# Rebalancing the weight absolute-sum tiles between the KV, Q and Wo phases, with the matching move of the first threshold and small reorderings around the FFN start and the w2 loads

A Trainium2 kernel in raw Bass for eight cores, reviewed for correctness before it was run.

## The reference

~~~python
import numpy as np
import jax
import jax.numpy as jnp
def _softmax(x, axis=-1):
    return jax.nn.softmax(x, axis=axis)
def _gelu(x):
    return jax.nn.gelu(x, approximate=True)
def _silu(x):
    return jax.nn.silu(x)
def _sigmoid(x):
    return jax.nn.sigmoid(x)
def _layernorm(x, axis=-1, eps=1e-5):
    m = jnp.mean(x, axis=axis, keepdims=True)
    v = jnp.var(x, axis=axis, keepdims=True)
    return (x - m) / jnp.sqrt(v + eps)
def _scatter_add(tgt, idx, src, axis=0):
    return tgt.at[idx].add(src)
def _segment_sum(src, seg, n):
    return jax.ops.segment_sum(src, seg, n)
kernel_name = 'mk_seq_postln_d1_jaxref_2048_ff2b0a'
def setup_inputs(seed: int = 0):
    np.random.seed(seed)
    _w = jnp.asarray
    def _L0_attn_setup():
        import jax, jax.numpy as jnp
        import numpy as np
        H = 16
        KVH = 4
        D = 128
        HID = 2048
        EPS = 1e-06
        GROUPS = H // KVH
        def elu_plus_one(x):
            return jax.nn.elu(x) + 1.0
        def _repeat_kv(x, b, s):
            x = x.reshape(b, s, KVH, 1, D)
            x = jnp.broadcast_to(x, (b, s, KVH, GROUPS, D))
            return x.reshape(b, s, H * D)
        def _split_heads(x, b, s, nh):
            return x.reshape(b, s, nh, D).transpose(0, 2, 1, 3)
        key = jax.random.key(seed)
        ks = jax.random.split(key, 8)
        s = 0.02
        return {'hidden_states': jax.random.normal(ks[0], (2, 4096, HID), jnp.float32), 'Wq': jax.random.normal(ks[1], (H * D, HID), jnp.float32) * s, 'bq': jnp.zeros((H * D,), jnp.float32), 'Wk': jax.random.normal(ks[2], (KVH * D, HID), jnp.float32) * s, 'bk': jnp.zeros((KVH * D,), jnp.float32), 'Wv': jax.random.normal(ks[3], (KVH * D, HID), jnp.float32) * s, 'bv': jnp.zeros((KVH * D,), jnp.float32), 'Wo': jax.random.normal(ks[4], (HID, H * D), jnp.float32) * s}
    _L0_attn_in = _L0_attn_setup()
    def _L0_ffn_setup():
        import jax, jax.numpy as jnp
        import numpy as np
        D_MODEL = 2048
        D_FF = 8192
        def absmean_quant(w):
            scale = jnp.mean(jnp.abs(w))
            mask = (jnp.abs(w) >= scale * 0.7).astype(w.dtype)
            return jnp.sign(w) * mask
        key = jax.random.key(seed)
        k_x, k_w1, k_w2 = jax.random.split(key, 3)
        x = jax.random.normal(k_x, (4, 4096, D_MODEL), dtype=jnp.float32)
        w1 = jax.random.normal(k_w1, (D_FF, D_MODEL), dtype=jnp.float32)
        b1 = jnp.zeros((D_FF,), dtype=jnp.float32)
        w2 = jax.random.normal(k_w2, (D_MODEL, D_FF), dtype=jnp.float32)
        b2 = jnp.zeros((D_MODEL,), dtype=jnp.float32)
        return {'x': x, 'w1': w1, 'b1': b1, 'w2': w2, 'b2': b2}
    _L0_ffn_in = _L0_ffn_setup()
    _d = {
        "L0_attn_hidden_states": _L0_attn_in["hidden_states"],
        "L0_attn_Wq": _L0_attn_in["Wq"],
        "L0_attn_bq": _L0_attn_in["bq"],
        "L0_attn_Wk": _L0_attn_in["Wk"],
        "L0_attn_bk": _L0_attn_in["bk"],
        "L0_attn_Wv": _L0_attn_in["Wv"],
        "L0_attn_bv": _L0_attn_in["bv"],
        "L0_attn_Wo": _L0_attn_in["Wo"],
        "L0_ffn_w1": _L0_ffn_in["w1"],
        "L0_ffn_b1": _L0_ffn_in["b1"],
        "L0_ffn_w2": _L0_ffn_in["w2"],
        "L0_ffn_b2": _L0_ffn_in["b2"],
    }
    _x0 = _d["L0_attn_hidden_states"]
    _d["L0_attn_hidden_states"] = jax.random.normal(jax.random.fold_in(jax.random.key(seed), 1), (4, 4096, 2048), dtype=_x0.dtype)
    del _x0
    return _d
def reference(L0_attn_hidden_states, L0_attn_Wq, L0_attn_bq, L0_attn_Wk, L0_attn_bk, L0_attn_Wv, L0_attn_bv, L0_attn_Wo, L0_ffn_w1, L0_ffn_b1, L0_ffn_w2, L0_ffn_b2):
    def _L0_attn_ref(hidden_states, Wq, bq, Wk, bk, Wv, bv, Wo):
        import jax, jax.numpy as jnp
        import numpy as np
        H = 16
        KVH = 4
        D = 128
        HID = 2048
        EPS = 1e-06
        GROUPS = H // KVH
        def elu_plus_one(x):
            return jax.nn.elu(x) + 1.0
        def _repeat_kv(x, b, s):
            x = x.reshape(b, s, KVH, 1, D)
            x = jnp.broadcast_to(x, (b, s, KVH, GROUPS, D))
            return x.reshape(b, s, H * D)
        def _split_heads(x, b, s, nh):
            return x.reshape(b, s, nh, D).transpose(0, 2, 1, 3)
        b, s, _ = hidden_states.shape
        q = hidden_states @ Wq.T + bq
        k = hidden_states @ Wk.T + bk
        v = hidden_states @ Wv.T + bv
        k = _repeat_kv(k, b, s)
        v = _repeat_kv(v, b, s)
        q = _split_heads(q, b, s, H)
        k = _split_heads(k, b, s, H)
        v = _split_heads(v, b, s, H)
        sq = elu_plus_one(q)
        sk = elu_plus_one(k)
        kv = jnp.einsum('bhsd,bhse->bhde', sk, v)
        qkv = jnp.einsum('bhsd,bhde->bhse', sq, kv)
        k_sum = sk.sum(axis=2)
        norm = jnp.einsum('bhsd,bhd->bhs', sq, k_sum)
        attn = qkv / (norm[..., None] + EPS)
        attn = attn.transpose(0, 2, 1, 3).reshape(b, s, H * D)
        return attn @ Wo.T
    def _L0_ffn_ref(x, w1, b1, w2, b2):
        import jax, jax.numpy as jnp
        import numpy as np
        D_MODEL = 2048
        D_FF = 8192
        def absmean_quant(w):
            scale = jnp.mean(jnp.abs(w))
            mask = (jnp.abs(w) >= scale * 0.7).astype(w.dtype)
            return jnp.sign(w) * mask
        w1_q = absmean_quant(w1)
        w2_q = absmean_quant(w2)
        h = jnp.einsum('bsd,fd->bsf', x, w1_q) + b1
        h = jax.nn.gelu(h, approximate=False)
        out = jnp.einsum('bsf,df->bsd', h, w2_q) + b2
        return out
    x = L0_attn_hidden_states
    x = _layernorm(x + _L0_attn_ref(x, L0_attn_Wq, L0_attn_bq, L0_attn_Wk, L0_attn_bk, L0_attn_Wv, L0_attn_bv, L0_attn_Wo), axis=-1)
    x = _layernorm(x + _L0_ffn_ref(x, L0_ffn_w1, L0_ffn_b1, L0_ffn_w2, L0_ffn_b2), axis=-1)
    return x
~~~

## The kernel before

This version passed the check below.

Parts that the change does not touch are left out, as marked.

~~~python
import contextlib
import numpy as np
import concourse.bass as bass
import concourse.mybir as mybir
from concourse.bass_utils import run_bass_kernel_spmd
F32 = mybir.dt.float32
BF16 = mybir.dt.bfloat16
FP8 = mybir.dt.float8e4
AF = mybir.ActivationFunctionType
ALU = mybir.AluOpType
EPS_ATTN = 1e-6
EPS_LN = 1e-5
CBAR = float(np.float32(0.7978845608))
K2048 = CBAR * 2048.0
C24 = float(2.0 ** -24)
C07 = float(np.float32(0.7))
KB = 1024
NSC = 32
NCH = 16
NFC = 64
W_KV0 = 8
NW_KV = 26
NW_Q = 32
NW_WO = 16
NW_ATT = NW_KV + NW_Q
NW_FULL = NW_ATT + NW_WO
NW_HALF = 2 * (128 - NW_FULL)
NW_ALL = NW_FULL + NW_HALF
NW_COL2 = NW_ALL - 64
NU = 64
NU_CL = 4
THR2_QUAD = 38
def w_behind_kv(sc):
    a, n = sc - W_KV0, NSC - W_KV0
    return range(NW_KV * a // n, NW_KV * (a + 1) // n) if a >= 0 else range(0)
def w_behind_q(n):
    return range(NW_KV + n // 2, NW_KV + (n + 1) // 2)
def w_behind_wo(i):
    a = NW_ATT + i // 3
    return range(a, a + 1) if i % 3 == 0 and i < 3 * NW_WO else range(0)
def w_behind_u(u):
    n = THR2_QUAD - 2
    return range(NW_HALF * min(u, n) // n, NW_HALF * min(u + 1, n) // n)
def w_slot(i):
    return i % 2 if i < NW_ATT else (i - NW_ATT) % 3
QORD = [(ic, t) for ic in range(13) for t in range(4)]
QORD += [(ic, t) for t in range(4) for ic in range(13, 16)]
ITEMS = [(0, 0), (0, 1), (1, 0), (1, 1), (0, 2), (0, 3), (1, 2), (1, 3)]
ITEMS += [(c, g) for c in range(2, NCH) for g in range(4)]
LAST = {c: ITEMS.index((c, 3)) for c in range(NCH)}
ENDS = {i: c for c, i in LAST.items()}
WO_BANK = [7, 1, 2, 0]
CL_BANK = [[3, 1, 2, 0], [4, 7, 5, 6], [0, 1, 2, 3], [4, 5, 6, 7]]
F2_BANK = [[4, 5, 6, 7], [0, 1, 2, 3]]
THR1_ITEM = 30
W1_PRE = 4
PRE_ITEM = [48, 52, 56, 60]
PRE2_QUAD = [40, 43, 46, 49, 52, 55, 58]
LN_FIRST = 4
W2_PRE = 7
def build_nc():
    nc = bass.Bass("TRN2", target_bir_lowering=False)
    es = contextlib.ExitStack()
    def din(name, shape):
        return nc.dram_tensor(name, shape, F32, kind="ExternalInput").ap()
    xb = din("xb", [8, 4, 128, 2048])
    xres = din("xres", [16, 128, 2048])
    wkh = din("wkh", [4, 128, 2048])
    wvh = din("wvh", [4, 128, 2048])
    wqh = din("wqh", [16, 128, 2048])
    woh = din("woh", [2, 8, 128, 2048])
    w1h = din("w1h", [64, 128, 2048])
    w2h = din("w2h", [4, 16, 128, 2048])
    bq = din("bq", [128, 16])
    bk = din("bk", [128, 512])
    bv = din("bv", [128, 512])
    b1 = din("b1", [128, 64])
    b2 = din("b2", [128, 2048])
    out = nc.dram_tensor("out", [2048, 2048], F32, kind="ExternalOutput").ap()
    x1s = nc.dram_tensor("x1s", [16, 128, 2048], F32, kind="Internal").ap()
    hd = nc.dram_tensor("hd", [2, 2, 128, 64 * 512], BF16, kind="Internal").ap()
    zs = nc.dram_tensor("zs", [16, 128, 2048], F32, kind="Internal").ap()
    w2qd = nc.dram_tensor("w2qd", [4, 128, 64 * 512], FP8, kind="Internal").ap()
    R1 = nc.alloc_sbuf_tensor("R1", [128, 32768], BF16)
    R3 = nc.alloc_sbuf_tensor("R3", [128, 32768], BF16)
    RW = nc.alloc_sbuf_tensor("RW", [128, 16384], BF16)
    MA = nc.alloc_sbuf_tensor("MA", [128, 4096], F32)
    MB = nc.alloc_sbuf_tensor("MB", [128, 4096], F32)
    MC = nc.alloc_sbuf_tensor("MC", [128, 3072], F32)
    r1, r1f = R1.ap(), R1.bitcast(F32).ap()
    r3, r3f, r38 = R3.ap(), R3.bitcast(F32).ap(), R3.bitcast(FP8).ap()
    rw, rwf, rw8 = RW.ap(), RW.bitcast(F32).ap(), RW.bitcast(FP8).ap()
    maf, mab = MA.ap(), MA.bitcast(BF16).ap()
    mbf, mbb, mb8 = MB.ap(), MB.bitcast(BF16).ap(), MB.bitcast(FP8).ap()
    mcf, mcb, mc8 = MC.ap(), MC.bitcast(BF16).ap(), MC.bitcast(FP8).ap()
    ident = nc.alloc_sbuf_tensor("ident", [128, 128], BF16).ap()
    kvsb = nc.alloc_sbuf_tensor("kvsb", [128, 512], BF16).ap()
    ksrep = nc.alloc_sbuf_tensor("ksrep", [128, 512], BF16).ap()
    bq_sb = nc.alloc_sbuf_tensor("bq_sb", [128, 16], F32).ap()
    bq1_sb = nc.alloc_sbuf_tensor("bq1_sb", [128, 16], F32).ap()
    b1_sb = nc.alloc_sbuf_tensor("b1_sb", [128, 64], F32).ap()
    stats = nc.alloc_sbuf_tensor("stats", [128, 8 * 24], F32).ap()
    mv = nc.alloc_sbuf_tensor("mv", [128, 16], F32).ap()
    lnv = nc.alloc_sbuf_tensor("lnv", [128, 8], F32).ap()
    rstd = nc.alloc_sbuf_tensor("rstd", [128, 8], F32).ap()
    thr = nc.alloc_sbuf_tensor("thr", [128, 8], F32).ap()
    c_none = nc.alloc_sbuf_tensor("c_none", [128, 1], F32).ap()
    c_eps_at = nc.alloc_sbuf_tensor("c_eps_at", [128, 1], F32).ap()
    c_eps_ln = nc.alloc_sbuf_tensor("c_eps_ln", [128, 1], F32).ap()
    PBt = [nc.alloc_psum_tensor(f"PB{i}", [128, 512], F32) for i in range(8)]
    PB = [t.ap() for t in PBt]
    PBb = [t.bitcast(BF16).ap() for t in PBt]
    def x_oth(blk, dc):
        return r3[:, blk * 8192 + dc * 512: blk * 8192 + (dc + 1) * 512]
    def x_own(t, dc):
        return r1[:, t * 8192 + dc * 512: t * 8192 + (dc + 1) * 512]
    def x_quarter(blk, q):
        base = r3 if blk < 4 else r1
        o = (blk % 4) * 8192 + q * 2048
        return base[:, o:o + 2048]
    def wk_sb(dc):
        return rw[:, dc * 512:(dc + 1) * 512]
    def wv_sb(dc):
        return rw[:, 8192 + dc * 512: 8192 + (dc + 1) * 512]
    def stage(j):
        return maf[:, j * 2048:(j + 1) * 2048] if j < 2 else mbf[:, 0:2048]
    def wq_sb(ic):
        o = (ic % 3) * 2048
        return mbb[:, o:o + 2048]
    bk1bc, bvbc = mbf[:, 2048:2560], mbf[:, 2560:3072]
# ... lines 131 to 184 left out
    def w2q_sb(s, g, q):
        if s == 0 and g == 0 and q < W2_PRE:
            o = 2 * q * KB if q < 4 else (2 + 2 * q) * KB
            return mb8[:, o:o + 2 * KB]
# ... lines 189 to 228 left out
    def sem(name):
        return es.enter_context(nc.semaphore(name))
# ... lines 231 to 279 left out
    N_THR = [0, 5, 11]
    N_W = [16 * (1 + sum(w_slot(b) == w_slot(i) for b in range(i))) for i in range(NW_FULL)]
    W_PREV = [max([b for b in range(i) if w_slot(b) == w_slot(i)], default=-1) for i in range(NW_FULL)]
    W_LAST = [max(b for b in range(NW_FULL) if w_slot(b) == j) for j in range(3)]
    N_ST = [sum(w_slot(b) == j for b in range(NW_FULL)) for j in range(3)]
# ... lines 285 to 291 left out
    def w2_stage(r):
        if r < W2_PRE:
            return w2_slot7
        j = (r - W2_PRE) % 3
        return maf[:, j * 2048:(j + 1) * 2048] if j < 2 else mcf[:, 0:2048]
    def w2_signal(r):
        return d_s7 if r < W2_PRE else (d_st[0], d_st[1], d_mc)[(r - W2_PRE) % 3]
    def w2_load_no(r):
        if r < W2_PRE:
            return 16 * (r + 1)
        j = (r - W2_PRE) % 3
        return 16 * ((N_ST[j] + 32 if j < 2 else 0) + (r - W2_PRE) // 3 + 1)
    def n_zst(i):
        return 16 * (i // 2 + 1)
    def sync_program(e):
        e.dma_start(out=bk1bc, in_=bk).then_inc(d_bk, 16)
        e.dma_start(out=bvbc, in_=bv).then_inc(d_bv, 16)
        e.dma_start(out=bq_sb, in_=bq).then_inc(d_bq, 16)
        e.dma_start(out=b1_sb, in_=b1).then_inc(d_b1, 16)
        e.wait_ge(v_sk, 8)
        e.wait_ge(t_kv, 8)
        def load_hid(P, half, a, b, signal):
            e.wait_ge(d_hs[2 * P + half], n_hs((b - 1) // 2))
            e.dma_start(out=hid_rows(a, b, half),
                        in_=hd[P, half, :, a * 512:b * 512]).then_inc(signal, 16)
        def load_w(i):
            if W_PREV[i] >= 0:
                e.wait_ge(a_abs, W_PREV[i] + 1)
            e.dma_start(out=stage(w_slot(i)), in_=w_tile(i)).then_inc(d_st[w_slot(i)], 16)
        for i in range(NW_ATT):
            load_w(i)
        e.wait_ge(t_q, 61)
        e.dma_start(out=yslot(0), in_=xres[0]).then_inc(d_yi[0], 16)
        e.dma_start(out=yslot(1), in_=xres[1]).then_inc(d_yi[1], 16)
        load_w(NW_ATT)
        load_w(NW_ATT + 1)
        e.wait_ge(t_q, 64)
        e.dma_start(out=yslot(2), in_=xres[2]).then_inc(d_yi[2], 16)
        e.dma_start(out=b2bc, in_=b2).then_inc(d_b2, 16)
        for i in range(NW_ATT + 2, NW_FULL):
            load_w(i)
        def load_w1(k):
            if k >= 2:
                e.wait_ge(v_w1, k - 1)
            else:
                e.wait_ge(a_abs, W_LAST[k] + 1)
            e.dma_start(out=stage(k % 2), in_=w1h[k]).then_inc(d_st[k % 2], 16)
        def load_half(u):
            if u < 2:
                e.wait_ge(a_abs, NW_FULL)
            elif u == 2:
                e.wait_ge(t_tr, 2 * NCH)
            else:
                e.wait_ge(a_abs, NW_FULL + u - 2)
            e.dma_start(out=stage_half(u), in_=w_half(u)).then_inc(d_h[u % 3], 16)
        for k in range(5):
            load_w1(k)
        for h in range(3):
            load_half(h)
        def load_w2(r):
            if r == 0:
                e.wait_ge(d_x1[2], 16 * 5)
            elif r < W2_PRE or r >= W2_PRE + 3:
                e.wait_ge(v_w2, r if r < W2_PRE else r - 2)
            elif r < W2_PRE + 2:
                e.wait_ge(v_w1, 63 + r - W2_PRE)
            else:
                e.wait_ge(t_m, n_m(63, M3))
                e.wait_ge(p_q, n_qs(31, Q2))
            e.dma_start(out=w2_stage(r), in_=w2h[r // 16, r % 16]).then_inc(w2_signal(r), 16)
        for u in range(NU):
            for h in w_behind_u(u - 1) if u >= 1 else ():
                if h + 3 < NW_HALF:
                    load_half(h + 3)
            if u + 2 in PRE2_QUAD:
                load_w2(PRE2_QUAD.index(u + 2))
            if 5 + u < NFC and u >= 1:
                load_w1(4 + u)
        load_w1(NFC - 1)
        load_w2(W2_PRE)
        load_w2(W2_PRE + 1)
        e.wait_ge(v_w2, W2_PRE)
        load_hid(0, 0, 0, 12, d_ha[0])
        e.wait_ge(t_m, n_m(62, M3))
        load_hid(0, 0, 12, 36, d_ha[1])
        e.wait_ge(t_m, n_m(63, M3))
        load_w2(W2_PRE + 2)
        load_hid(0, 0, 36, 60, d_ha[2])
        for r in range(W2_PRE + 3, 15):
            load_w2(r)
        e.wait_ge(d_hs[2], n_hs(31))
        e.wait_ge(d_hs[3], n_hs(31))
        load_hid(0, 0, 60, 64, d_ha[3])
        e.wait_ge(v_q, n_q(63, VC22))
        e.wait_ge(a_h, n_h(63, H22))
        e.wait_ge(d_hs[1], n_hs(31))
        for i in range(4):
            load_hid(0, 1, 16 * i, 16 * i + 16, d_hb[i])
            load_w2(15 + i)
        for r in range(19, 64):
            load_w2(r)
        e.wait_ge(t_z, 28)
        load_hid(1, 0, 0, 12, d_ha[0])
        load_hid(1, 0, 12, 36, d_ha[1])
        load_hid(1, 0, 36, 60, d_ha[2])
        load_hid(1, 0, 60, 64, d_ha[3])
        def reload_w2(g, qt):
            if qt < 3:
                e.wait_ge(t_w2, 15 * (3 + g) + 4 * (qt + 1))
            else:
                e.wait_ge(t_z, 8 * (4 + g))
            e.dma_start(out=r38[:, qt * 8192:(qt + 1) * 8192],
                        in_=w2qd[g, :, qt * 8192:(qt + 1) * 8192]).then_inc(d_w2l[qt], 16)
        e.wait_ge(d_w2s[0], 16 * 32)
        e.wait_ge(d_w2s[1], 16 * 32)
        for qt in range(4):
            reload_w2(0, qt)
        for i in range(4):
            load_hid(1, 1, 16 * i, 16 * i + 16, d_hb[i])
        for g in range(1, 4):
            for qt in range(4):
                reload_w2(g, qt)
        for j in range(3):
            e.wait_ge(d_o2[j], 16 * (3 if j < 2 else 2))
    def gpsimd_program(e):
        for q in range(4):
            e.dma_start(out=rw[:, q * 2048:(q + 1) * 2048], in_=wkh[q]).then_inc(d_wk[q], 16)
            e.dma_start(out=x_quarter(0, q), in_=xb[0, q]).then_inc(d_x0[q], 16)
        for q in range(4):
            e.dma_start(out=rw[:, 8192 + q * 2048: 8192 + (q + 1) * 2048],
                        in_=wvh[q]).then_inc(d_wv[q], 16)
        e.memset(ident, 1.0).then_inc(p_id)
        e.wait_ge(p_id, 1)
        e.affine_select(ident, ident, pattern=[[-1, 128]], compare_op=ALU.is_equal, fill=0.0,
                        base=0, channel_multiplier=1).then_inc(p_id)
        for blk in range(1, 8):
            for q in range(4):
                e.dma_start(out=x_quarter(blk, q), in_=xb[blk, q]).then_inc(
                    d_xq[q] if blk == 1 else d_x[blk], 16)
        e.wait_ge(t_kv, 8)
        for ic in range(2):
            e.dma_start(out=wq_sb(ic), in_=wqh[ic]).then_inc(d_wq[ic], 16)
        e.wait_ge(v_sv, NSC)
        e.wait_ge(v_kb, NSC)
        e.dma_start(out=wq_sb(2), in_=wqh[2]).then_inc(d_wq[2], 16)
        e.wait_ge(t_kv, NSC)
        for ic in range(3, 16):
            e.wait_ge(t_q, 4 * (ic - 2))
            e.dma_start(out=wq_sb(ic), in_=wqh[ic]).then_inc(d_wq[ic % 3], 16)
            if ic - 3 < 8:
                e.dma_start(out=wo_pair(0, ic - 3), in_=woh[0, ic - 3]).then_inc(d_wo[0], 16)
        for pr in range(8):
            if pr % 4 == 0:
                e.wait_ge(t_q, 55 + 3 * (pr // 4))
            e.dma_start(out=wo_pair(1, pr), in_=woh[1, pr]).then_inc(d_wo[1], 16)
        e.wait_ge(d_b2, 16)
        for c in range(NCH):
            e.wait_ge(v_xb, c + 1)
            e.tensor_tensor(yslot(c), yslot(c), b2bc, ALU.add).then_inc(p_b2)
            e.wait_ge(p_b2, c + 1)
            e.dma_start(out=x1s[c], in_=yslot(c)).then_inc(d_x1[c % 3], 16)
            if c + 3 < NCH:
                e.wait_ge(d_x1[c % 3], 16 * (c // 3 + 1))
                e.dma_start(out=yslot(c + 3), in_=xres[c + 3]).then_inc(d_y[c % 3], 16)
# ... lines 456 to 530 left out
    def tensor_program(e):
        def kv_products(sc):
            e.wait_ge(v_sk, sc + 1)
            e.wait_ge(v_sv, sc + 1)
            for h in range(4):
                ins = e.matmul(PB[4 + h][:, 0:129], sk_sb(sc)[:, h * 128:(h + 1) * 128],
                               sv_sb(sc)[:, h * 129:(h + 1) * 129],
                               start=(sc == 0), stop=(sc == NSC - 1))
            ins.then_inc(t_kv)
        def quarter(blk, q, w, done):
            for c in range(4):
                if q == 0 and w is wv_sb:
                    e.wait_ge(v_kb, 4 * blk + c + 1)
                elif q == 0 and blk == 1:
                    e.wait_ge(v_sv, c + 1)
                for dc in range(4 * q, 4 * q + 4):
# ... lines 547 to 563 left out
        for q in range(4):
            quarter(1, q, wv_sb, t_v)
        for sc in range(8, NSC):
            blk, cc = sc // 4, sc % 4
            xs = x_oth if blk < 4 else x_own
# ... lines 569 to 584 left out
            ins.then_inc(t_v)
        kv_products(NSC - 1)
        def qkv(m):
            h = QORD[m][0] // 4
# ... lines 589 to 594 left out
            e.matmul(PB[5 + m % 2], ksrep[:, h * 128:(h + 1) * 128], sq_sb(m),
                     start=True, stop=True).then_inc(t_n)
            e.matmul(PB[3 + m % 2], kvsb[:, h * 128:(h + 1) * 128], sq_sb(m),
                     start=True, stop=True).then_inc(t_qk)
        e.wait_ge(v_sv, NSC)
        e.wait_ge(v_kb, NSC)
        for n, (ic, t) in enumerate(QORD):
            if n >= 3:
                e.wait_ge(v_sq, n - 2)
            if t == 0:
                e.wait_ge(d_wq[ic % 3], 16 * (ic // 3 + 1))
            for dc in range(16):
                ins = e.matmul(PB[n % 3], wq_sb(ic)[:, dc * 128:(dc + 1) * 128], x_own(t, dc),
                               start=(dc == 0), stop=(dc == 15))
            ins.then_inc(t_q)
            if n >= 2:
                qkv(n - 2)
        def transposes(c):
            e.wait_ge(v_xb, c + 1)
            if c == 0:
                e.wait_ge(a_l, 64)
                e.wait_ge(p_id, 2)
            for half in range(2):
                if c >= 1:
                    e.wait_ge(a_x1T, 2 * c - 1 + half)
                for j in range(8):
                    dc = half * 8 + j
                    ins = e.transpose(PBb[5 + half][:, j * 128:(j + 1) * 128],
                                      x1bf[:, dc * 128:(dc + 1) * 128], ident)
                ins.then_inc(t_tr)
        def threshold(no, bank):
            e.wait_ge(v_thr, N_THR[no] + no + 2)
            e.matmul(PB[bank][:, 0:1], ones, thr[:, 6:7], start=True, stop=True).then_inc(t_thr)
        for i, (c, g) in enumerate(ITEMS):
            if i == 0:
                e.wait_ge(v_kvev, 8)
                e.wait_ge(d_wo[0], 128)
            elif i <= 3:
                e.wait_ge(v_sq, (0, 62, 63, 64)[i])
            else:
                e.wait_ge(v_y, i - 3)
            if i == 4:
                e.wait_ge(d_wo[1], 128)
            if g == 0 and c % 4 == 0:
                e.wait_ge(v_at, QORD.index((15, c // 4)) + 1)
            for ic in range(16):
                ins = e.matmul(PB[WO_BANK[i % 4]], attn_chunk(c, ic), wo_sb(ic, g),
                               start=(ic == 0), stop=(ic == 15))
            ins.then_inc(t_wo)
            if i < 2:
                qkv(62 + i)
            if i - 4 in ENDS:
                transposes(ENDS[i - 4])
            if i == THR1_ITEM:
                threshold(0, 4)
        for u in range(NU_CL):
            j, P = u // 2, u % 2
            e.wait_ge(v_w1, 2 * j + 2)
            for o, (th, par) in enumerate(((0, 0), (0, 1), (1, 0), (1, 1))):
                if u == 0:
                    e.wait_ge(v_y, (60, 62, 63, 64)[o])
                    e.wait_ge(a_x1T, 16)
                if u == 1:
                    if o == 0:
                        e.wait_ge(v_thr, N_THR[1])
                        e.wait_ge(a_x1T, 24)
                    if o == 2:
                        e.wait_ge(a_x1T, 32)
                if u >= 2:
                    e.wait_ge(a_h, 4 * (u - 2) + 4)
                for dc in range(16):
                    ins = e.matmul(PB[CL_BANK[u][o]], w1q_sb(2 * j + par)[:, dc * 128:(dc + 1) * 128],
                                   xblk(P, dc // 8, th)[:, (dc % 8) * 512:(dc % 8 + 1) * 512],
                                   start=(dc == 0), stop=(dc == 15))
                ins.then_inc(t_cl)
                if u == 0 and o == 2:
                    transposes(15)
        def product(u, i, w, x):
            for dc in range(8):
                ins = e.matmul(PB[m_bank(u, i)], w[:, dc * 128:(dc + 1) * 128], x[:, dc * 512:(dc + 1) * 512],
                               start=(dc == 0), stop=(dc == 7))
            ins.then_inc(t_m)
        for u in range(NU_CL, NU):
            j, P = u // 2, u % 2
            first = u == NU_CL
            if u == THR2_QUAD:
                e.wait_ge(v_q, n_q(u - 1, VH1))
                threshold(1, THR2_BANK)
            if P == 0:
                e.wait_ge(p_q, n_qs(j, Q1))
            if u < NU_CL + 2:
                e.wait_ge(v_bs, 2 * P + 2)
            if first:
                e.wait_ge(a_h, 12)
            elif u >= NU_CL + 2:
                e.wait_ge(v_q, n_q(u - 2, VC22))
            product(u, M1, w_sum(j, 1), xsum(P, 0))
            if u < NU_CL + 2:
                e.wait_ge(v_bs, 4 + 2 * P + 2)
            if not first:
                e.wait_ge(a_c, n_c(u - 1, C1))
                e.wait_ge(v_q, n_q(u - 1, VF2))
            product(u, M4, w_half_block(2 * j + 1, 1), xblk(P, 1, 0))
            if not first:
                e.wait_ge(a_c, n_c(u - 1, C4))
            product(u, M5, w_sum(j, 0), xblk(P, 1, 1))
            if P == 0:
                e.wait_ge(p_q, n_qs(j, Q6))
            if u < NU_CL + 2:
                e.wait_ge(p_bs, P + 1)
            if not first:
                e.wait_ge(a_c, n_c(u - 1, C5))
                e.wait_ge(v_q, n_q(u - 1, VF1))
            product(u, M6, w_sum(j, 2), xsum(P, 1))
            if P == 0:
                e.wait_ge(p_q, n_qs(j, Q7))
            if u == THR2_QUAD:
                e.wait_ge(v_thr, N_THR[2])
            if first:
                e.wait_ge(a_h, 16)
            else:
                e.wait_ge(v_q, n_q(u - 1, VH1))
            product(u, M7, w_sum(j, 3), xsum(P, 2))
            if P == 0:
                e.wait_ge(p_q, n_qs(j, Q2))
            if not first:
                e.wait_ge(v_q, n_q(u - 1, VF))
            product(u, M2, w_sum(j, 4), xblk(P, 0, 0))
            if not first:
                e.wait_ge(v_q, n_q(u - 1, VH2))
            product(u, M3, w_half_block(2 * j, 0), xblk(P, 0, 1))
        for s in range(2):
            for g in range(4 if s == 0 else 3):
                for P in range(2):
                    p = s * 8 + 2 * g + P
                    for q in range(16):
                        if P == 0:
                            if s == 0:
                                e.wait_ge(v_w2, g * 16 + q + 1)
                            elif q % 4 == 0:
                                e.wait_ge(d_w2l[q // 4], 16 * (g + 1))
                        if g == 0 and P == 0 and q in (0, 3, 9, 15):
                            e.wait_ge(d_ha[(0, 3, 9, 15).index(q)], 16 * (s + 1))
                        if g == 0 and P == 1 and q % 4 == 0:
                            e.wait_ge(d_hb[q // 4], 16 * (s + 1))
                        for j in range(4):
                            fc = 4 * q + j
                            for cc in range(4):
                                if fc == 0:
                                    if p >= 2:
                                        e.wait_ge(v_z, 4 * (p - 2) + cc + 1)
# ... lines 746 to 753 left out
                                if fc == 63:
                                    ins.then_inc(t_z)
                        if P == 1 and q < 15:
                            ins.then_inc(t_w2)
        for c in range(8):
            e.wait_ge(v_z, 48 + c + 1)
            for q in range(16):
                if c == 0 and q % 4 == 0:
                    e.wait_ge(d_w2l[q // 4], 16 * 4)
                for j in range(4):
# ... lines 764 to 769 left out
    def vector_program(e):
# ... lines 771 to 790 left out
        def make_sk(sc):
# ... lines 792 to 795 left out
            elif sc >= 10:
                e.wait_ge(t_kv, sc - 1)
            e.scalar_tensor_tensor(sk_sb(sc), ek(sc), 1.0, kb1(sc), ALU.min, ALU.max).then_inc(v_sk)
        def make_sv(sc, bank):
            e.wait_ge(t_v, sc + 1)
# ... lines 801 to 806 left out
        for b in range(2):
# ... lines 808 to 811 left out
            for sc in range(4 * b, 4 * b + 4):
                make_sv(sc, sc % 4)
        for sc in range(8, NSC):
            add_bk(sc, sc % 2)
            make_sk(sc)
            make_sv(sc, 2 + sc % 2)
        e.wait_ge(t_kv, NSC)
        for h in range(4):
            e.tensor_copy(kvsb[:, h * 128:(h + 1) * 128], PB[4 + h][:, 0:128]).then_inc(v_kvev)
            e.tensor_copy(ksrep[:, h * 128:(h + 1) * 128],
                          PB[4 + h][:, 128:129].to_broadcast([128, 128])).then_inc(v_kvev)
        def normalise(m):
            e.wait_ge(t_qk, m + 1)
            e.wait_ge(a_r, m + 1)
            e.tensor_tensor(attn(QORD[m][1], QORD[m][0]), PB[3 + m % 2], rn(m), ALU.mult).then_inc(v_at)
        e.wait_ge(v_sv, NSC)
        for n, (ic, t) in enumerate(QORD):
            e.wait_ge(a_eq, n + 1)
# ... lines 830 to 833 left out
            e.scalar_tensor_tensor(sq_sb(n), PB[n % 3], bq1_sb[:, ic:ic + 1], eq(n),
                                   ALU.add, ALU.max).then_inc(v_sq)
            if n >= 3:
                normalise(n - 3)
# ... lines 838 to 882 left out
        def tern_w2(g, q):
# ... lines 884 to 892 left out
            elif q == 0:
                e.wait_ge(a_abs, NW_ALL)
            elif q == W2_PRE:
                e.wait_ge(t_m, n_m(62, M3))
            ternary(w2q_sb(0, g, q), w2_stage(r), 1, n_tern[0], v_w2)
# ... lines 898 to 918 left out
        for i, (c, g) in enumerate(ITEMS):
# ... lines 920 to 930 left out
            if i - 2 in ENDS:
                finish_chunk(ENDS[i - 2])
            if i == THR1_ITEM - 2:
                begin_threshold(0)
            if i == THR1_ITEM + 1:
                finish_threshold(0)
            if i in PRE_ITEM:
# ... lines 938 to 995 left out
        def aggregate(s):
            e.wait_ge(v_bz, 32 * (s + 1))
            e.wait_ge(a_rs, NCH)
            for c in range(8):
                e.bn_aggr(mv[:, 2 * c:2 * c + 2], st_all(c)).then_inc(v_lt)
        for q in range(W2_PRE, 16):
            tern_w2(0, q)
        for c in range(4):
# ... lines 1004 to 1044 left out
    def scalar_program(e):
# ... lines 1046 to 1053 left out
        e.wait_ge(v_init, 6)
        for sc in range(NSC):
            e.wait_ge(v_kb, sc + 1)
            if sc >= 2:
# ... lines 1058 to 1061 left out
        def inverse(m):
# ... lines 1063 to 1065 left out
            else:
                e.wait_ge(v_sk, NSC)
            e.activation(rn(m), PB[5 + m % 2], AF.Ln, bias=c_eps_at).then_inc(a_l)
            e.wait_ge(a_l, m + 1)
            e.activation(rn(m), rn(m), AF.Exp, scale=-1.0).then_inc(a_r)
        e.wait_ge(d_bq, 16)
        e.wait_ge(v_sk, NSC)
        for n, (ic, t) in enumerate(QORD):
            e.wait_ge(t_q, n + 1)
            if n >= 2:
                e.wait_ge(v_sq, n - 1)
            e.activation(eq(n), PB[n % 3], AF.Exp, bias=bq_sb[:, ic:ic + 1]).then_inc(a_eq)
            if n >= 3:
                inverse(n - 3)
            for i in w_behind_q(n):
                abs_tile(i)
        inverse(61)
        inverse(62)
        inverse(63)
        def chunk_rstd(c):
            e.wait_ge(v_ag, c + 1)
            if c >= 2:
                e.wait_ge(v_x1, c - 1)
            if c >= 1:
                e.wait_ge(a_rs, c)
            e.activation(lnv[:, c % 2:c % 2 + 1], mv[:, 2 * (c % 2) + 1:2 * (c % 2) + 2], AF.Ln,
                         bias=c_eps_ln).then_inc(a_ls)
            e.wait_ge(a_ls, c + 1)
            e.activation(rstd[:, c % 2:c % 2 + 1], lnv[:, c % 2:c % 2 + 1], AF.Exp,
                         scale=-0.5).then_inc(a_rs)
        def evict_x1T(c):
            for half in range(2):
                e.wait_ge(t_tr, 2 * c + half + 1)
                e.activation(x1T_chunk(c, half),
                             PBb[5 + half].rearrange("p (dc s) -> p dc s", dc=8),
                             AF.Copy).then_inc(a_x1T)
        for i in range(64):
            if i - 1 in ENDS:
                chunk_rstd(ENDS[i - 1])
            if i - 4 in ENDS:
                evict_x1T(ENDS[i - 4])
            for w in w_behind_wo(i):
                abs_tile(w)
        chunk_rstd(15)
        def rstd_all():
            e.wait_ge(v_lt, 8)
            e.wait_ge(v_x1, NCH)
            e.activation(lnv, mv.rearrange("p (c two) -> p c two", two=2)[:, :, 1], AF.Ln,
                         bias=c_eps_ln).then_inc(a_ls2)
            e.wait_ge(a_ls2, 1)
            e.activation(rstd, lnv, AF.Exp, scale=-0.5).then_inc(a_rs2)
        def load_x1r(s, g, c):
            i = s * 32 + g * 8 + c
            if i == 0:
                for j in range(3):
                    e.wait_ge(d_x1[j], 16 * (6 if j == 0 else 5))
                e.wait_ge(v_thr, N_THR[2])
            if i >= 2:
                e.wait_ge(d_zs[i % 2], n_zst(i - 2))
                e.wait_ge(v_bz, i - 1)
            e.dma_start(out=zt(i), in_=x1s[s * 8 + c, :, g * 512:(g + 1) * 512]).then_inc(d_zt[i % 2], 16)
        def store_hid(u, half):
            j, P = u // 2, u % 2
            e.wait_ge(a_h, n_h(u, H21 if half == 0 else H22))
            e.dma_start(out=hd[P, half, :, 2 * j * 512:(2 * j + 2) * 512],
                        in_=hb_half(P, half)).then_inc(d_hs[2 * P + half], 16)
        def gelu(u, half, par, src):
            j, P = u // 2, u % 2
            if j == 0 and P == 1:
                e.wait_ge(p_b2, NCH)
            if j >= 1 and par == 0:
                e.wait_ge(d_hs[2 * P + half], n_hs(j - 1))
            e.activation(hb(P, half, par), src, AF.Gelu,
                         bias=b1_sb[:, 2 * j + par:2 * j + par + 1]).then_inc(a_h)
        e.wait_ge(d_b1, 16)
        for u in range(NU_CL):
            for o, (th, par) in enumerate(((0, 0), (0, 1), (1, 0), (1, 1))):
                e.wait_ge(t_cl, 4 * u + o + 1)
                gelu(u, th, par, PB[CL_BANK[u][o]])
                if o % 2 == 1:
                    store_hid(u, th)
                if u == 0 and o == 2:
                    evict_x1T(15)
            for h in w_behind_u(u):
                abs_half(h)
        def copy_product(u, i, k, slot):
            e.wait_ge(t_m, n_m(u, i))
            if u >= NU_CL + 2:
                e.wait_ge(a_h, n_h(u - 2, H22))
            e.activation(tq(u, slot), PB[m_bank(u, i)], AF.Copy).then_inc(a_c)
        for u in range(NU_CL, NU):
            halves = list(w_behind_u(u))
            if u > NU_CL:
                e.wait_ge(v_q, n_q(u - 1, VC12))
                gelu(u - 1, 1, 0, tq(u - 1, 2))
            copy_product(u, M1, C1, 0)
            if u > NU_CL:
                store_hid(u - 1, 0)
            for h in halves[:1]:
                abs_half(h)
            copy_product(u, M4, C4, 1)
            copy_product(u, M5, C5, 2)
            if u > NU_CL:
                e.wait_ge(v_q, n_q(u - 1, VC22))
                gelu(u - 1, 1, 1, tq(u - 1, 0))
            for h in halves[1:]:
                abs_half(h)
            if u > NU_CL:
                store_hid(u - 1, 1)
            e.wait_ge(v_q, n_q(u, VF))
            gelu(u, 0, 0, tq(u, 3))
            e.wait_ge(v_q, n_q(u, VC21))
            gelu(u, 0, 1, tq(u, 1))
        store_hid(NU - 1, 0)
        e.wait_ge(v_q, n_q(NU - 1, VC12))
        gelu(NU - 1, 1, 0, tq(NU - 1, 2))
        e.wait_ge(v_q, n_q(NU - 1, VC22))
        gelu(NU - 1, 1, 1, tq(NU - 1, 0))
        store_hid(NU - 1, 1)
        for g in range(4):
            for c in range(8):
                load_x1r(0, g, c)
        rstd_all()
        for g in range(3):
            for c in range(8):
                load_x1r(1, g, c)
        for c in range(8):
            if c == 0:
                e.wait_ge(d_zs[0], 16 * 28)
                e.wait_ge(d_zs[1], 16 * 28)
                for j in range(3):
                    e.wait_ge(d_o1[j], 16 * (3 if j < 2 else 2))
            if c < 3:
                e.dma_start(out=zbuf(c % 3)[:, 0:1536], in_=zs[8 + c, :, 0:1536]).then_inc(d_zb[c % 3], 16)
                e.dma_start(out=zbuf(c % 3)[:, 1536:2048],
                            in_=x1s[8 + c, :, 1536:2048]).then_inc(d_zb[c % 3], 16)
        for c in range(8):
            e.wait_ge(v_lt, 8 + c + 1)
            e.wait_ge(v_ln, 8)
            e.activation(lnv[:, c:c + 1], mv[:, 2 * c + 1:2 * c + 2], AF.Ln, bias=c_eps_ln).then_inc(a_ls2)
            e.wait_ge(a_ls2, 2 + c)
            e.activation(rstd[:, c:c + 1], lnv[:, c:c + 1], AF.Exp, scale=-0.5).then_inc(a_rs2)
            if c + 3 < 8:
                n = c + 3
                e.wait_ge(d_o2[c % 3], 16 * (c // 3 + 1))
                e.dma_start(out=zbuf(n % 3)[:, 0:1536], in_=zs[8 + n, :, 0:1536]).then_inc(d_zb[n % 3], 16)
                e.dma_start(out=zbuf(n % 3)[:, 1536:2048],
                            in_=x1s[8 + n, :, 1536:2048]).then_inc(d_zb[n % 3], 16)
    with nc.Block() as block:
        block.sync(sync_program)
        block.gpsimd(gpsimd_program)
        block.vector(vector_program)
        block.scalar(scalar_program)
        block.tensor(tensor_program)
    es.close()
    return nc
_NC_CACHE = {}
# ... lines 1223 to 1264 left out
~~~

## The change

The change spreads the ScalarE absolute-sum work over the weight tiles more evenly. Fewer tiles run early in the KV phase, four tiles move from the Q phase to the Wo phase, and the last Q steps carry none. The first threshold moves four items later to follow its inputs. The transposes and eviction of chunk 15 now follow the fourth product of FFN step 0, and two more w2 loads are issued before the third hidden-activation load so that the ternary work is fed sooner.

~~~diff
--- before.py
+++ after.py
@@ -19,10 +19,10 @@
 NCH = 16
 NFC = 64
 W_KV0 = 8
 NW_KV = 26
-NW_Q = 32
-NW_WO = 16
+NW_Q = 28
+NW_WO = 20
 NW_ATT = NW_KV + NW_Q
 NW_FULL = NW_ATT + NW_WO
 NW_HALF = 2 * (128 - NW_FULL)
 NW_ALL = NW_FULL + NW_HALF
@@ -30,12 +30,13 @@
 NU = 64
 NU_CL = 4
 THR2_QUAD = 38
 def w_behind_kv(sc):
-    a, n = sc - W_KV0, NSC - W_KV0
-    return range(NW_KV * a // n, NW_KV * (a + 1) // n) if a >= 0 else range(0)
+    def upto(sc):
+        return max(0, (sc - W_KV0) // 2) if sc <= 16 else 4 + (NW_KV - 4) * (sc - 16) // (NSC - 16)
+    return range(upto(sc), upto(sc + 1))
 def w_behind_q(n):
-    return range(NW_KV + n // 2, NW_KV + (n + 1) // 2)
+    return range(NW_KV + n // 2, NW_KV + (n + 1) // 2) if n < 2 * NW_Q else range(0)
 def w_behind_wo(i):
     a = NW_ATT + i // 3
     return range(a, a + 1) if i % 3 == 0 and i < 3 * NW_WO else range(0)
 def w_behind_u(u):
@@ -51,9 +52,9 @@
 ENDS = {i: c for c, i in LAST.items()}
 WO_BANK = [7, 1, 2, 0]
 CL_BANK = [[3, 1, 2, 0], [4, 7, 5, 6], [0, 1, 2, 3], [4, 5, 6, 7]]
 F2_BANK = [[4, 5, 6, 7], [0, 1, 2, 3]]
-THR1_ITEM = 30
+THR1_ITEM = 34
 W1_PRE = 4
 PRE_ITEM = [48, 52, 56, 60]
 PRE2_QUAD = [40, 43, 46, 49, 52, 55, 58]
 LN_FIRST = 4
@@ -374,11 +375,12 @@
         load_hid(0, 0, 0, 12, d_ha[0])
         e.wait_ge(t_m, n_m(62, M3))
         load_hid(0, 0, 12, 36, d_ha[1])
         e.wait_ge(t_m, n_m(63, M3))
-        load_w2(W2_PRE + 2)
+        for r in range(W2_PRE + 2, W2_PRE + 5):
+            load_w2(r)
         load_hid(0, 0, 36, 60, d_ha[2])
-        for r in range(W2_PRE + 3, 15):
+        for r in range(W2_PRE + 5, 15):
             load_w2(r)
         e.wait_ge(d_hs[2], n_hs(31))
         e.wait_ge(d_hs[3], n_hs(31))
         load_hid(0, 0, 60, 64, d_ha[3])
@@ -666,9 +668,9 @@
                     ins = e.matmul(PB[CL_BANK[u][o]], w1q_sb(2 * j + par)[:, dc * 128:(dc + 1) * 128],
                                    xblk(P, dc // 8, th)[:, (dc % 8) * 512:(dc % 8 + 1) * 512],
                                    start=(dc == 0), stop=(dc == 15))
                 ins.then_inc(t_cl)
-                if u == 0 and o == 2:
+                if u == 0 and o == 3:
                     transposes(15)
         def product(u, i, w, x):
             for dc in range(8):
                 ins = e.matmul(PB[m_bank(u, i)], w[:, dc * 128:(dc + 1) * 128], x[:, dc * 512:(dc + 1) * 512],
@@ -1143,9 +1145,9 @@
                 e.wait_ge(t_cl, 4 * u + o + 1)
                 gelu(u, th, par, PB[CL_BANK[u][o]])
                 if o % 2 == 1:
                     store_hid(u, th)
-                if u == 0 and o == 2:
+                if u == 0 and o == 3:
                     evict_x1T(15)
             for h in w_behind_u(u):
                 abs_half(h)
         def copy_product(u, i, k, slot):
~~~

## The check

The check is the build for the chip, then a run in the instruction-level simulator with its race detector on. The run must end, and the outputs must be finite and agree with the reference within bounds. The ways it can end:

A. it passes
B. a data race: two accesses to the same memory (SBUF, PSUM or DRAM) that nothing orders, a PSUM bank conflict among them
C. a semaphore race: a wait that different increments can meet, or an increment or clear that is not ordered with a wait and can change what the wait sees
D. deadlock or hang: instructions wait on each other for ever, whether the build finds the cycle, the simulator stops, or the run times out
E. NaN or inf turns up in an output or on the way
F. wrong values: finite, but they differ from the reference by more than the check allows
G. a read of memory that was never written or still holds another tile's data, or an access out of bounds
H. the build refuses the kernel: no space, an operand or instruction that the hardware rules do not allow, or a check of the builder such as low-precision accumulation
I. the chip stops the program with an error

## The review, before the run

**Tile totals.** `NW_ATT` goes from 58 to 54. `NW_FULL` stays 26+28+20 = 74, so `NW_HALF` (108) and `NW_ALL` (182) do not change. The new `upto` gives 0 at sc=8, 4 at sc=16 and 26 at sc=32, monotonically. `w_behind_q` covers 26..53, the last at n=55. `w_behind_wo` covers 54..73 at i=0,3,…,57. Every tile appears once and in order, so `a_abs` still equals tile index + 1.

**Stage slots.** Tiles 54, 55 and 56 take slots 0, 1 and 2. Slot 2 overlays the first two `wq_sb` buffers, and its first load still follows `e.wait_ge(t_q, 64)`. `N_W`, `W_PREV`, `N_ST` and `W_LAST` are derived, so their counts follow. `W_LAST` becomes [72, 73, 71]; it was [73, 71, 72].

**First threshold.** Tile 63 is now summed at ScalarE i=27. The begin, matmul and finish steps fall at items 32, 34 and 35, the old schedule moved by four. Bank 4 is idle there (`WO_BANK` uses 7,1,2,0 and the transposes use 5 and 6). Safe.

**Chunk 15 move.** The transposes and `evict_x1T(15)` both go after o=3. Step u=0 needs only `a_x1T` 16. Step u=1 needs 24, then 32 before it writes banks 5 and 6. PE and ScalarE use the same order. Safe.

**w2 loads.** `load_w2(10)` and `load_w2(11)` wait for `v_w2` 8 and 9, which come from ternaries 7 and 8. Their inputs are loaded earlier on the same queue, and the visible ternary waits need no `d_ha[2]`. Safe.

**Early w1 ternaries, the least trusted place.** `PRE_ITEM = [48, 52, 56, 60]` is unchanged. The branch body is not shown. It has `W1_PRE = 4` entries, and `load_w1(2)` waits for `v_w1 >= 1`, so it is almost certainly the first four w1 ternaries on VectorE.

Ternary 0 reads `stage(0)`, which `load_w1(0)` fills after `e.wait_ge(a_abs, W_LAST[k] + 1)`.

- Before: that value was 74, from tile 73 at i = 3·(73−58) = 45. The last statistics ScalarE needed were `chunk_rstd(10)` at i=44, and VectorE has them before item 48.
- After: the value is 73, from tile 72 at i = 3·(72−54) = 54. ScalarE must first pass i=52, where `if i - 1 in ENDS: chunk_rstd(ENDS[i - 1])` runs `chunk_rstd(12)`, because ENDS[51] = 12. That waits for `v_ag >= 13`.

Chunk 12 consists of items 48 to 51. VectorE is held in item 48 by the ternary, so it cannot process items 49, 50 and 51 or aggregate chunk 12.

The cycle is:
- VectorE at item 48 waits for the load of w1 tile 0.
- Sync holds that load until `a_abs` reaches 73.
- ScalarE must pass i=52 before it sums tile 72.
- `chunk_rstd(12)` waits for VectorE to finish item 51.

Sync cannot break it. Loading tile 73 needs only `a_abs` 71, but the w1 load behind it needs 73. PE soon stops too, since `e.wait_ge(v_y, i - 3)` limits it to a few items ahead. More DMA does not help, because this is an ordering cycle and not a matter of speed. The threshold constant moved with the tiles, while the ternary items did not.

**Other failure kinds.** The diff also exposes slot 2 staying in use until i=51 instead of 42. If the early w1 output overlapped it, a race would be possible, but ternary 0 never starts. Arithmetic, shapes and dtypes are untouched, and the threshold divisors are not in the diff. The remaining doubt is the hidden branch body: if it does not wait on the staged w1 load, the kernel would pass.

Chances: A 6%, B 3%, C 1%, D 87%, E 0.5%, F 1%, G 0.5%, H 0.5%, I 0.5%.

Forecast: D

## The result

The version deadlocked.

~~~text
DeadlockException: Deadlock detected!
simulate(): machine quiescent with 5 timeline(s) still parked — deadlock:
  core 0 I-11638: parked on SemWait { wait: SyncWait { sync_type: semaphore, id: 210, ant_name: Some("v_xb"), wait_mode: sem_ge_imm, wait_value: Some(12), wait_reg: None }, receive_overhead_ns: 12 }
  core 0 I-203: parked on SemWait { wait: SyncWait { sync_type: semaphore, id: 222, ant_name: Some("a_abs"), wait_mode: sem_ge_imm, wait_value: Some(73), wait_reg: None }, receive_overhead_ns: 0 }
  core 0 I-2655: parked on SemWait { wait: SyncWait { sync_type: semaphore, id: 129, ant_name: Some("d_st0"), wait_mode: sem_ge_imm, wait_value: Some(560), wait_reg: None }, receive_overhead_ns: 11 }
  core 0 I-5879: parked on SemWait { wait: SyncWait { sync_type: semaphore, id: 192, ant_name: Some("t_tr"), wait_mode: sem_ge_imm, wait_value: Some(23), wait_reg: None }, receive_overhead_ns: 4 }
  core 0 I-917: parked on SemWait { wait: SyncWait { sync_type: semaphore, id: 210, ant_name: Some("v_xb"), wait_mode: sem_ge_imm, wait_value: Some(12), wait_reg: None }, receive_overhead_ns: 8 }
  Core 0: ACT waits for PE, PE waits for DVE, DVE waits for SP, SP waits for ACT.
  Core 0: ACT is stuck at I-5879 (EventSemaphore, just before kernel.py:1101): t_tr (Sem192) is 22 and must be >= 23. PE I-11647 (Matmult, kernel.py:624) would add 1, but comes 9 instructions after I-11638, where PE is stuck; 9 more instructions would add to it.
  Core 0: PE is stuck at I-11638 (EventSemaphore, just before kernel.py:624): v_xb (Sem210) is 11 and must be >= 12. DVE I-2668 (TensorCopy, kernel.py:920) would add 1, but comes 13 instructions after I-2655, where DVE is stuck; 4 more instructions would add to it.
  Core 0: DVE is stuck at I-2655 (EventSemaphore, just before kernel.py:869): d_st0 (Sem129) is 544 and must be >= 560. SP I-204 (DMACopy, kernel.py:339) would add 16, but comes 1 instruction after I-203, where SP is stuck; 50 more instructions would add to it.
  Core 0: SP is stuck at I-203 (EventSemaphore, just before kernel.py:339): a_abs (Sem222) is 71 and must be >= 73. ACT I-5884 (Activation, kernel.py:1051) would add 1, but comes 5 instructions after I-5879, where ACT is stuck; 110 more instructions would add to it.
  Core 0: PL is stuck at I-917 (EventSemaphore, just before kernel.py:452): v_xb (Sem210) is 11 and must be >= 12. DVE I-2668 (TensorCopy, kernel.py:920) would add 1, but comes 13 instructions after I-2655, where DVE is stuck; 4 more instructions would add to it.
~~~

## The repair

A later version passed the same check. Against the failing version:

~~~diff
--- before.py
+++ after.py
@@ -31,35 +31,36 @@
 NU_CL = 4
 THR2_QUAD = 38
 def w_behind_kv(sc):
     def upto(sc):
         return max(0, (sc - W_KV0) // 2) if sc <= 16 else 4 + (NW_KV - 4) * (sc - 16) // (NSC - 16)
     return range(upto(sc), upto(sc + 1))
 def w_behind_q(n):
     return range(NW_KV + n // 2, NW_KV + (n + 1) // 2) if n < 2 * NW_Q else range(0)
 def w_behind_wo(i):
-    a = NW_ATT + i // 3
-    return range(a, a + 1) if i % 3 == 0 and i < 3 * NW_WO else range(0)
+    def upto(i):
+        return min(NW_WO, (5 * i + 11) // 12)
+    return range(NW_ATT + upto(i), NW_ATT + upto(i + 1))
 def w_behind_u(u):
     n = THR2_QUAD - 2
     return range(NW_HALF * min(u, n) // n, NW_HALF * min(u + 1, n) // n)
 def w_slot(i):
     return i % 2 if i < NW_ATT else (i - NW_ATT) % 3
 QORD = [(ic, t) for ic in range(13) for t in range(4)]
 QORD += [(ic, t) for t in range(4) for ic in range(13, 16)]
 ITEMS = [(0, 0), (0, 1), (1, 0), (1, 1), (0, 2), (0, 3), (1, 2), (1, 3)]
 ITEMS += [(c, g) for c in range(2, NCH) for g in range(4)]
 LAST = {c: ITEMS.index((c, 3)) for c in range(NCH)}
 ENDS = {i: c for c, i in LAST.items()}
 WO_BANK = [7, 1, 2, 0]
 CL_BANK = [[3, 1, 2, 0], [4, 7, 5, 6], [0, 1, 2, 3], [4, 5, 6, 7]]
 F2_BANK = [[4, 5, 6, 7], [0, 1, 2, 3]]
-THR1_ITEM = 34
+THR1_ITEM = 30
 W1_PRE = 4
 PRE_ITEM = [48, 52, 56, 60]
 PRE2_QUAD = [40, 43, 46, 49, 52, 55, 58]
 LN_FIRST = 4
 W2_PRE = 7
 def build_nc():
     nc = bass.Bass("TRN2", target_bir_lowering=False)
     es = contextlib.ExitStack()
     def din(name, shape):
~~~

## Which parts matter

Each of these was run through the same check:

- only the part of the repair at lines 40 to 41 (from `a = NW_ATT + i // 3`) of the failing version: passed the check
- only the part of the repair at lines 56 to 56 (from `THR1_ITEM = 34`) of the failing version: deadlocked, as before

## Why

**The lines.** `NW_WO` went from 16 to 20, while `w_behind_wo` still handed out one tile per three items (`a = NW_ATT + i // 3`) and `PRE_ITEM = [48, 52, 56, 60]` stayed put. `NW_ATT` is now 26+28 = 54, so Wo tiles 54..73 are summed by ScalarE at i = 0, 3, …, 57. Slot 0 last holds tile 72, so `W_LAST[0] + 1` is 73. Tile 72 is summed at i = 3·(72−54) = 54. In the passing version slot 0 ended with tile 73, summed at i = 3·(73−58) = 45.

**Each engine's position in its own code order.**

- **SP** has issued every full-tile load. Tile 73 needed only `a_abs` 71. Next comes `load_w1(0)`, with `e.wait_ge(a_abs, W_LAST[k] + 1)`. The tool shows 71 against 73.
- **DVE** waits for `d_st0` 560. Slot 0 holds 27 + 7 = 34 full tiles, and 34·16 = 544 is the value shown. The 35th load is w1 tile 0. The body of that branch is not printed, but the count fits the first `PRE_ITEM`, item 48. `finish_chunk(11)` comes later, at item 49, because `ENDS[47]` is 11.
- **PE** is past the product of item 51 and stands in `transposes(11)`, which waits for `v_xb` 12. It is 11.
- **ACT** is at i=51, in `evict_x1T(11)`, which waits for `t_tr` 2·11+0+1 = 23. It is 22. In that trip `abs_tile` follows the eviction, so `a_abs` stands at 71 (tile 70 was summed at i=48). Tile 72 lies three trips further on.

SP therefore waits for a sum that ACT reaches only after its eviction. ACT waits for PE's transposes, PE for DVE's chunk 11, and DVE for the load that SP holds. Pool waits for the same `v_xb` and is a bystander. Chunk 12's `chunk_rstd(12)` at i=52 would have blocked ACT again before tile 72.

**The repair.** The new `w_behind_wo` gives tile k of this phase to the first i with 5i+16 ≥ 12(k+1). Tile 72 (k=18) is then summed at i=43 and tile 73 at i=45. Before those sums ACT needs at most `evict_x1T(9)` (i=43) and `chunk_rstd(10)` (i=44). DVE's share of both falls before item 48, so the cycle is gone. This cures the order; it does not hide the check.

Run alone, that part passed. `THR1_ITEM` back to 30 alone still deadlocked, so that line has nothing to do with the fault. The KV and Q distributions, the chunk 15 move and the w2 loads stay in the passing version.

**Not settled.** The DVE branch at item 48 is known only through the counts and the tool's line. Counting suggests that tile 72 at i ≤ 50 and tile 73 at i ≤ 54 would also do (not run). Whether the old `PRE_ITEM` moved later would work is not run either.

## On a chip

The same hang would be expected on a chip: each engine waits in its own program order for an increment that lies behind another engine's wait, whatever the timing. The Trainium skill's page "Debugging Trainium Hangs" lists an unsatisfiable set of semaphore waits as a cause of kernel hangs, ending in an execute timeout. No chip run is shown.

## The review in hindsight

The review was right. The deciding step was to turn `W_LAST` into an item number: "from tile 72 at i = 3·(72−54) = 54", and to set it against the unchanged `PRE_ITEM` 48. It also inferred the hidden branch body from `W1_PRE` and from the wait in `load_w1(2)`, and the `d_st0` value of 560 bears that out.

One link of its cycle is not the one that closed first. It wrote "ScalarE must first pass i=52, where … `chunk_rstd(12)`", and there named no ScalarE waits but the statistics ones. The same loop also holds `if i - 4 in ENDS: evict_x1T(ENDS[i - 4])`. `ENDS[47]` is 11, so at i=51 ACT already waits for `transposes(11)`, which waits for `v_xb` 12, which DVE gives at item 49. That brings PE into the cycle.

The review treated PE as a bystander stopped by `e.wait_ge(v_y, i - 3)`. In the run PE was past that wait for item 51 and stood at `v_xb`. The blocker it named is real but one trip later, and the verdict does not change.

## What to carry to other kernels

When work tiles are moved between phases, compute at which trip the last tile of each buffer slot is now consumed, and compare it with the trip at which another engine first needs that slot's next load. Schedule constants that are plain lists do not follow the derived counts.
Then list every wait that the consuming engine passes before that step, in the same trip too and with all branches of its loop included, and check that none needs, directly or through a third engine, work the waiting engine does later. Here a shift from 45 to 54 crossed item 48, and bringing the sums back to trips 43 and 45 was enough.
